# A change to a kernel

A Trainium2 kernel in raw Bass. Each change is traced through the code before it is run; then its result is given, and at the end why.

## The inputs

From the reference program:

~~~python
kernel_name = 'mk_adaln_ffn_d1_seqx_r4_8b305b'
~~~

The reference program's inputs, by name, type and shape:

~~~text
x: float32 [128, 64, 1024]
cond_128: float32 [128, 128]
L0_cond_W0: float32 [128, 128]
L0_cond_b0: float32 [128]
L0_cond_W1: float32 [128, 128]
L0_cond_b1: float32 [128]
L0_cond_W2: float32 [128, 8]
L0_cond_b2: float32 [8]
L0_cond_weight: float32 [8, 64, 64, 1]
L0_cond_bias_k: float32 [8, 64]
L0_ffn_base_W: float32 [1024, 1024]
L0_ffn_router_W: float32 [8, 1024]
L0_ffn_lora_A: float32 [8, 1024, 16]
L0_ffn_lora_B: float32 [8, 16, 1024]
~~~

## The kernel

This version passes the check below. Parts that the changes do not touch are left out, as marked.

~~~python
import concourse.bass as bass
from concourse import mybir
from contextlib import ExitStack
def adaln_ffn_kernel(nc, x, params, mix_t, bias_k, base_t, side, lora_b, out):
    f32, f32r = mybir.dt.float32, mybir.dt.float32r
    ALU, ACT, AX = mybir.AluOpType, mybir.ActivationFunctionType, mybir.AxisListType
    B, C, D = x.shape
    P = 128
    PAR = P // C
    NT = B // PAR
    NP = NT // 2
    K = bias_k.shape[0]
    E, R, _ = lora_b.shape
    ER = E * R
    SD = ER + E
    BANK = 512
    HALF = 4
    WP = 2
# ... lines 19 to 22 left out
    B11, B21, T3, T1, T2, T4, B22 = range(7)
    BLOCK = HALF * BANK
# ... lines 25 to 28 left out
    A11, A12, A22, S3, S2, S1, S4 = range(7)
    x_t = x.rearrange("(t b) c d -> t (b c) d", b=PAR)
    x_rows = x.rearrange("(p b) (c s) d -> p s (b c) d", b=2 * PAR, s=2)
    out_rows = out.rearrange("(p b) (c s) d -> p s (b c) d", b=2 * PAR, s=2)
    bias_dram = nc.dram_tensor("bias_rows", [2, B * CP], f32)
    ctx = ExitStack()
    with ctx:
        def sem(name):
            return ctx.enter_context(nc.semaphore(name))
        top = [16512]
        def place(name, cols, dt=f32, parts=P):
            at = top[0]
            top[0] += -(-cols * 4 // 32) * 32
            return at, nc.alloc_sbuf_tensor_at(name, [parts, cols], dt, offset=at)
        def over(name, cols, at, dt=f32, parts=P):
            return nc.alloc_sbuf_tensor_at(name, [parts, cols], dt, offset=at)
        w_hi_at, w_hi = place("w_hi", WCOLS, f32r)
        w_lo_at, w_lo = place("w_lo", WCOLS, f32r)
        _, lb_hi = place("lb_hi", D, f32r)
        lb_lo_at, lb_lo = place("lb_lo", D, f32r)
        x_sb = [place(f"x_sb{m}", D)[1] for m in range(2)]
        ya_at, ya = place("ya", 4 * BANK)
# ... lines 51 to 53 left out
        for n, o in enumerate(("a11", "a12", "a22", "s3", "s2", "s1", "s4")):
            at, hi = place(f"{o}_hi", BANK, f32r)
# ... lines 56 to 58 left out
        out_at, out_sb = [], []
# ... lines 60 to 70 left out
        _, mid_hi = place("mid_hi", P, f32r)
        _, mid_lo = place("mid_lo", P, f32r)
# ... lines 73 to 91 left out
        earlier = earlier2[:, :].rearrange("p (a b) -> p a b", a=E)
# ... lines 93 to 98 left out
        a21_lo = over("a21_lo", BANK, s2_at, f32r)
        c_raw = w_raw[:, T3 * BLOCK:(T3 + 1) * BLOCK]
        d_raw = w_raw[:, B22 * BLOCK:(B22 + 1) * BLOCK]
        mlp_at = op_at[A12]
        PCOLS = params.shape[1]
        mlp = over("mlp", PCOLS, mlp_at)
        cond_t, w0_sb, w1_sb = (mlp[:, n * P:(n + 1) * P] for n in range(3))
        w2_sb = mlp[:, 3 * P:3 * P + K]
        b0_sb, b1_sb = (mlp[:, 3 * P + K + n:3 * P + K + n + 1] for n in range(2))
        b2_sb = mlp[:, 3 * P + K + 2:3 * P + 2 * K + 2]
        h1, h2 = (over(f"h{n}", P, mlp_at + (3 + n) * P * 4 + 256) for n in range(2))
        scaled = over("scaled", C * K, u2_at)
        pick_half = over("pick_half", 2 * PAR * C, ya_at + 2 * PAR * P * 4)
        hot = over("hot", BANK, ya_at + 3 * BANK * 4, f32r)
        parity = over("parity", P, ya_at + 2 * BANK * 4)
        parity2 = over("parity2", PAR, ya_at + (2 * BANK + P) * 4)
        own_tile = over("own_tile", NT, ya_at + (2 * BANK + 2 * P) * 4)
        att_spread = over("att_spread", NT * K, p1_at)
# ... lines 117 to 123 stand in the diff
        pb = ctx.enter_context(nc.psum_tensor("pb", [P, 2 * BANK], f32))
        pc = ctx.enter_context(nc.psum_tensor("pc", [P, BANK], f32))
# ... lines 126 to 132 stand in the diff
        SLOG = slice(LEAD + BANK + ER, LEAD + BANK + SD)
        SALL = slice(LEAD + BANK, LEAD + BANK + SD)
        params_in, mix_i_in, bk_in, side_in, lb_in = (sem(n) for n in (
            "params_in", "mix_i_in", "bk_in", "side_in", "lb_in"))
        a_in, b_in, c_in, d_in, t1_in = (sem(n) for n in ("a_in", "b_in", "c_in", "d_in", "t1_in"))
        neg_b11_set, neg_b22_set, neg_t3_set, neg_t2_set = (sem(n) for n in (
            "neg_b11_set", "neg_b22_set", "neg_t3_set", "neg_t2_set"))
        zeros_set, consts_set, pick_set = sem("zeros_set"), sem("consts_set"), sem("pick_set")
        mlp_mm, mlp_act, att_step, att_exp = sem("mlp_mm"), sem("mlp_act"), sem("att_step"), sem("att_exp")
        att_tr, att_t_ready, bias_mm, bias_ready, bias_out = (sem(n) for n in (
            "att_tr", "att_t_ready", "bias_mm", "bias_ready", "bias_out"))
        att_bc_mm, scaled_set, summed_set, bias_bc_mm, bias_set = (sem(n) for n in (
            "att_bc_mm", "scaled_set", "summed_set", "bias_bc_mm", "bias_set"))
# ... lines 146 to 151 left out
        spread_set, att_rows_mm, att_rows_set = sem("spread_set"), sem("att_rows_mm"), sem("att_rows_set")
# ... lines 153 to 156 left out
        out_stored = [[sem(f"out_stored{k}{s}") for s in range(2)] for k in range(2)]
        mixed, y_ready = sem("mixed"), sem("y_ready")
        p1_mm, p2_mm, p7_mm, p6_mm, p5_mm, p4_mm, p3_mm = (sem(f"p{n}_mm") for n in (1, 2, 7, 6, 5, 4, 3))
        op_mm = {A11: p1_mm, A12: p2_mm, S3: p7_mm, S2: p6_mm, S1: p5_mm, A22: p4_mm, S4: p3_mm}
# ... lines 161 to 165 left out
        op_lo_set = [sem(f"op_lo_set{n}") for n in range(7)]
# ... lines 167 to 169 left out
        route_step, exps_ready, side_b_kept = sem("route_step"), sem("exps_ready"), sem("side_b_kept")
        mid_tr, mid_hi_ready, mid_lo_ready = sem("mid_tr"), sem("mid_hi_ready"), sem("mid_lo_ready")
        up11_mm, up12_mm, up21_mm, up22_mm = (sem(f"up{n}_mm") for n in (11, 12, 21, 22))
        out11_p12, out11_up, out12_done = sem("out11_p12"), sem("out11_up"), sem("out12_done")
        out21_p74, out21_up = sem("out21_p74"), sem("out21_up")
# ... lines 175 to 180 stand in the diff
            return isinstance(p, int) and p == NP - 1
        def plain(p):
            return isinstance(p, int) and p < 2
        def opening(p):
            return isinstance(p, int) and p == 2
        def mixes_after(p):
            return not (isinstance(p, int) and p >= NP - 2)
        def over_pairs(eng, first_pair, second_pair, body):
# ... lines 189 to 192 left out
            with eng.Fori(2, NP // 2 - 1) as i:
                for k in range(2):
                    body(i * 2 + k, k)
            for p in range(NP - 2, NP):
                body(p, p % 2)
        def w_piece(blk, n):
            at = blk * BLOCK + n * BLOCK // WP
# ... lines 200 to 204 left out
        def y_block(h, s):
            at = (2 * h + s) * BANK
# ... lines 207 to 212 left out
        def _(sp):
            sp.dma_start(mlp[:, :], params).then_inc(params_in, 16)
            sp.dma_start(mix_i[:, :], mix_t).then_inc(mix_i_in, 16)
            sp.dma_start(bk_sb[:, :], bias_k).then_inc(bk_in, 16)
            sp.dma_start(a_raw, base_t[0, :, :]).then_inc(a_in, 16)
            sp.dma_start(x_sb[0][:, :], x_t[0, :, :]).then_inc(x_in[0], 16)
            sp.dma_start(w_raw[W_SIDE], side).then_inc(side_in, 16)
            sp.dma_start(x_sb[1][:, :], x_t[1, :, :]).then_inc(x_in[1], 16)
            sp.dma_start(b_raw, base_t[2, :, :]).then_inc(b_in, 16)
            sp.dma_start(c_raw, base_t[1, :, :]).then_inc(c_in, 16)
            sp.dma_start(d_raw, base_t[3, :, :]).then_inc(d_in, 16)
            sp.dma_start(lb_raw[:, :], lora_b.rearrange("e r d -> (e r) d")).then_inc(lb_in, 16)
            sp.dma_start(w_raw[w_block(T1)], base_t[1, :, :]).then_inc(t1_in, 16)
            def next_x(n):
                for m in range(2):
                    sp.wait_ge(mixed, 4 * n + m - 1)
                    sp.dma_start(x_sb[m][:, :], x_t[2 * n + m, :, :]).then_inc(x_in[m], 16)
            def next_bias(n):
                for m in range(2):
                    sp.wait_ge(y_ready, 4 * n + m - 1)
# ... lines 233 to 235 left out
            def load_residual(p, k):
                for s in range(2):
                    if not (isinstance(p, int) and p < 2):
                        sp.wait_ge(out_stored[k][s], 8 * (p - k))
                    sp.dma_start(out_sb[k][s][:, :], x_rows[p, s, :, :]).then_inc(res_in[k][s], 16)
            next_x(1)
            sp.wait_ge(bias_out, 16)
# ... lines 243 to 254 left out
            def store(p, k):
                if plain(p):
                    sp.wait_ge(plain_out, 4 * p + 2)
                else:
                    sp.wait_ge(out11_up, p - 1)
                    sp.wait_ge(out12_done, p - 1)
                sp.dma_start(out_rows[p, 0, :, :], out_sb[k][0][:, :]).then_inc(out_stored[k][0], 16)
                if plain(p):
                    sp.wait_ge(plain_out, 4 * p + 4)
                else:
                    sp.wait_ge(out21_up, p - 1)
# ... lines 266 to 278 stand in the diff
            nc.gpsimd.memset(earlier, 1.0).then_inc(zeros_set, 1)
            pool.wait_ge(zeros_set, 2)
            nc.gpsimd.affine_select(out=ident[:, :], in_=ident[:, :], compare_op=ALU.not_equal, fill=1.0,
# ... lines 282 to 289 stand in the diff
            for n in range(WP):
                pool.wait_ge(w_hi_set[B11], n + 1)
                nc.gpsimd.tensor_tensor(w_lo[w_piece(B11, n)], w_raw[w_piece(T2, n)],
                                        w_hi[w_piece(B11, n)].bitcast(f32), ALU.subtract).then_inc(w_lo_set[B11], 1)
            def add_to(blk, of, done):
                nc.gpsimd.dma_start(w_raw[w_block(blk)], neg[of][:, :], accum_op=ALU.add).then_inc(done, 16)
# ... lines 296 to 298 left out
            def sum_s2(n):
# ... lines 300 to 303 left out
                else:
                    pool.wait_ge(op_lo_set[S2], n - 2)
                nc.gpsimd.tensor_tensor(s2[:, :], y_block(0, 1), y_block(1, 1), ALU.add).then_inc(s2_set, 1)
            def sums_s1_s4(n):
                pool.wait_ge(s2_set, n - 1)
                if not opening(n):
                    pool.wait_ge(op_lo_set[S1], n - 2)
                    if not last(n):
                        pool.wait_ge(summed_set, 2 * n + 4)
                nc.gpsimd.tensor_tensor(s1[:, :], s2[:, :], y_block(0, 0), ALU.add).then_inc(s1_set, 1)
                pool.wait_ge(op_lo_set[A12], n + 1)
                nc.gpsimd.tensor_tensor(y_block(1, 0), y_block(1, 0), s2[:, :], ALU.subtract).then_inc(s4_set, 1)
            def add_u2(p, k):
                pool.wait_ge(u2_ready, p - 1)
                pool.wait_ge(out22_p7, p - 1)
                for s, half, done in ((1, 1, u2_in22), (0, 1, u2_in12), (1, 0, u2_in21)):
                    pool.wait_ge(res_in[k][s], 8 * (p - k) + 16)
                    o = out_sb[k][s][:, half * BANK:(half + 1) * BANK]
                    nc.gpsimd.tensor_tensor(o, o, u2[:, :], ALU.add).then_inc(done, 1)
# ... lines 323 to 329 left out
            def second_pair():
                pool.wait_ge(w_lo_set[B11], WP)
# ... lines 332 to 347 left out
        @block.tensor
        def _(pe):
            def keep_warm(times):
                for _ in range(times):
# ... lines 352 to 376 stand in the diff
                if h == 0 and j == 0:
                    pe.wait_ge(x_in[m], 16 * n + 16)
                    pe.wait_ge(mix_set[m], PAR * n + PAR)
                if j == 0 and not (first(n) and h == 0):
                    pe.wait_ge(y_ready, 4 * n + q - 1)
                c = h * HALF + j
                mm = nc.tensor.matmul(y_ps[q % 2][:, j * P:(j + 1) * P], x_sb[m][:, c * P:(c + 1) * P],
                                      mix_w[m][:, :], start=True, stop=True)
                if j == HALF - 1:
                    mm.then_inc(mixed, 1)
# ... lines 387 to 395 stand in the diff
                pe.wait_ge(op_hi_set[o], count)
                pe.wait_ge(op_lo_set[o], count)
            def wait_block(p, blk, j):
                if opening(p) and j % (HALF // WP) == 0:
                    pe.wait_ge(w_lo_set[blk], j // (HALF // WP) + 1)
            def product(o, blk, to, j, begin):
                at = blk * BLOCK + j * BANK
                for n, (y, w) in enumerate(SPLITS):
                    mm = nc.tensor.matmul(to[:, 0:BANK], y[o][:, j * P:(j + 1) * P], w[:, at:at + BANK],
                                          start=(begin and j == 0 and n == 0), stop=(j == HALF - 1 and n == 2),
                                          skip_group_check=True)
                return mm
            def product_with_side(o, blk, to, j, half, begin):
                at = blk * BLOCK + j * BANK
                side = SIDE0 + (half * HALF + j) * SD
                for n, (y, w) in enumerate(SPLITS):
                    start, stop = (begin and j == 0 and n == 0), (j == HALF - 1 and n == 2)
                    nc.tensor.matmul(to[:, LEAD:BANK], y[o][:, j * P:(j + 1) * P], w[:, at:at + HEAD],
                                     start=start, stop=stop, skip_group_check=True)
                    tail = bass.AP(w[:, :].tensor, at + HEAD, [[WCOLS, P], [side - at - HEAD, 2], [1, SD]])
                    mm = nc.tensor.matmul(to[:, BANK:BANK + 2 * SD].rearrange("p (a n) -> p a n", a=2),
                                          y[o][:, j * P:(j + 1) * P], tail, start=start, stop=stop,
                                          skip_group_check=True)
# ... lines 419 to 423 left out
            def plain_head(y, w, start, stop, blk, to, j):
                at = blk * BLOCK + j * BANK
                nc.tensor.matmul(to[:, LEAD:BANK], y, w[:, at:at + HEAD], start=start, stop=stop,
                                 skip_group_check=True)
            def plain_tail(y, w, start, stop, blk, to, j, half):
                at = blk * BLOCK + j * BANK
                side = SIDE0 + (half * HALF + j) * SD
                tail = bass.AP(w[:, :].tensor, at + HEAD, [[WCOLS, P], [side - at - HEAD, 2], [1, SD]])
                return nc.tensor.matmul(to[:, BANK:BANK + 2 * SD].rearrange("p (a n) -> p a n", a=2), y, tail,
                                        start=start, stop=stop, skip_group_check=True)
            def plain_with_side(hi, lo, blk, to, j, half, begin):
                for y, w, start, stop in plain_splits(hi, lo, j, begin):
                    plain_head(y, w, start, stop, blk, to, j)
                    mm = plain_tail(y, w, start, stop, blk, to, j, half)
                return mm
            def first_product():
                hi, lo = op_hi[A11], op_lo[A11]
                passes = [list(plain_splits(hi, lo, j, True)) for j in range(HALF)]
                pe.wait_ge(a11_first_set, 1)
                pe.wait_ge(op_hi_set[A11], 1)
                pe.wait_ge(w_hi_set[B11], WP)
                pe.wait_ge(side_hi_set, 1)
# ... lines 446 to 459 stand in the diff
            def plain_product(hi, lo, high_w, low_w, to, j, begin):
                cols = slice(j * BANK, (j + 1) * BANK)
                for n, (y, w) in enumerate(((hi, high_w), (hi, low_w), (lo, high_w))):
                    mm = nc.tensor.matmul(to[:, 0:BANK], y[:, j * P:(j + 1) * P], w[:, cols],
                                          start=(begin and j == 0 and n == 0), stop=(j == HALF - 1 and n == 2),
                                          skip_group_check=True)
                return mm
            def transpose_mid(t, to=pd):
                pe.wait_ge(route_step, ROUTE * t + ROUTE)
                nc.tensor.transpose(to[:, 0:P], mid[:, :], ident[:, :]).then_inc(mid_tr, 1)
            def wait_mid(t):
                pe.wait_ge(mid_hi_ready, t + 1)
                pe.wait_ge(mid_lo_ready, t + 1)
            def up(half, to, begin, done):
                cols = slice(half * BANK, (half + 1) * BANK)
                for n, (m, w) in enumerate(((mid_hi, lb_hi), (mid_hi, lb_lo), (mid_lo, lb_hi))):
                    mm = nc.tensor.matmul(to[:, :], m[:, :], w[:, cols], start=(begin and n == 0), stop=(n == 2),
                                          skip_group_check=True)
                mm.then_inc(done, 1)
            def plain_up_base(half, to):
                for m, w in ((mid_hi, lb_hi), (mid_hi, lb_lo), (mid_lo, lb_hi)):
                    at = half * BANK
                    nc.tensor.matmul(to[:, LEAD:BANK], m[:, :], w[:, at:at + HEAD], start=False, stop=True,
                                     skip_group_check=True)
# ... lines 484 to 486 left out
            def plain_pair(p):
# ... lines 488 to 491 left out
                def wait_low(done, j):
                    if first(p) and j % (HALF // WP) == 0:
                        pe.wait_ge(done, j // (HALF // WP) + 1)
                if first(p):
                    first_product()
                    pe.wait_ge(bk_in, 16)
                    pe.wait_ge(bias_set, 2)
                    nc.tensor.matmul(bias_ps, att_t[:, :], bk_sb[:, :], start=True, stop=True).then_inc(bias_mm, 1)
# ... lines 500 to 502 left out
                else:
                    wait_operand(A11, p)
# ... lines 505 to 535 left out
                for j in range(HALF):
                    wait_low(w_lo_set[B22], j)
# ... lines 538 to 552 left out
                transpose_mid(2 * p + 1, pc)
                for j in range(HALF):
                    mm = plain_product(*a22, *b22, pd, j, False)
                mm.then_inc(p4_mm, 1)
                wait_mid(2 * p + 1)
                plain_up_base(0, pb)
                up(1, pd, False, plain_up)
            def closing(p):
                wait_operand(A22, p)
                pe.wait_ge(out22_p7, p - 1)
                for j in range(HALF):
                    mm = product_with_side(A22, T4, pb, j, 1, False)
                    if j == HALF - 1:
                        mm.then_inc(p4_mm, 1)
                    if j == 2:
                        pe.wait_ge(u2_ready, p - 1)
                        transpose_mid(2 * p)
                wait_mid(2 * p)
                up(0, pd, True, up11_mm)
                pe.wait_ge(y_ready, 4 * NP)
                up(1, y_ps[1], True, up12_mm)
                wait_operand(S1, p)
                pe.wait_ge(out22_up, p - 2)
                for j in range(HALF):
                    mm = product(S1, T1, pc, j, True)
                    if j == HALF - 1:
# ... lines 579 to 597 stand in the diff
                        mix_chunk(p + 1, q, j)
                wait_operand(A11, p)
                if opening(p):
                    pe.wait_ge(plain_out, 5)
                else:
                    pe.wait_ge(out11_p12, p - 2)
                pe.wait_ge(route_step, 2 * ROUTE * p - ROUTE)
                for j in range(HALF):
                    mm = product_with_side(A11, B11, pa, j, 0, True)
# ... lines 607 to 609 left out
                    if j == 1 and not opening(p):
                        pe.wait_ge(out11_up, p - 2)
                        transpose_mid(2 * p - 1)
                if not opening(p):
                    wait_mid(2 * p - 1)
                    up(0, pd, True, up21_mm)
                    pe.wait_ge(out12_done, p - 2)
# ... lines 617 to 640 left out
                else:
                    pe.wait_ge(out21_up, p - 2)
# ... lines 643 to 652 left out
                if not opening(p):
                    pe.wait_ge(out22_up, p - 2)
# ... lines 655 to 669 left out
                up(0, pd, True, up11_mm)
                wait_operand(S4, p)
                pe.wait_ge(out22_p5, p - 1)
                for j in range(HALF):
                    mm = product(S4, B22, pc, j, False)
                mm.then_inc(p3_mm, 1)
                up(1, pc, False, up12_mm)
            over_pairs(pe, lambda: plain_pair(0), lambda: plain_pair(1), body)
        @block.scalar
        def _(act):
            nc.scalar.activation(warm[:, :], nc.const_aps.tensor(0.0, (P, 1)), ACT.Gelu)
            def take_hi(blk, n):
                nc.scalar.activation(w_hi[w_piece(blk, n)], w_raw[w_piece(T4 if blk == B21 else blk, n)],
                                     ACT.Copy).then_inc(w_hi_set[blk], 1)
            def negate(blk, to, done):
                for n in range(WP):
                    nc.scalar.activation(neg[to][half_block(n)], w_raw[w_piece(blk, n)], ACT.Copy,
                                         scale=-1.0).then_inc(done, 1)
# ... lines 688 to 694 stand in the diff
                    rows = slice(b * C, (b + 1) * C)
                    dst = mix_w[m][rows, :].rearrange("i (s b c) -> i s b c", s=2, b=PAR)
                    nc.scalar.copy(dst[:, :, b, :], summed[m][rows, :].rearrange("i (s c) -> i s c", s=2)
                                   ).then_inc(mix_set[m], 1)
            act.wait_ge(params_in, 16)
            act.wait_ge(mlp_mm, 1)
            nc.scalar.activation(h1[:, :], mlp_ps[1][:, 0:P], ACT.Gelu, bias=b0_sb).then_inc(mlp_act, 1)
            act.wait_ge(mlp_mm, 2)
            nc.scalar.activation(h2[:, :], mlp_ps[0][:, 0:P], ACT.Gelu, bias=b1_sb).then_inc(mlp_act, 1)
            nc.scalar.activation(warm[:, :], nc.const_aps.tensor(0.0, (P, 1)), ACT.Exp)
            act.wait_ge(att_step, 2)
            nc.scalar.activation(exps[:, :], att[:, :], ACT.Exp, bias=att_nm[:, :],
                                 accum_out=att_sum[:, :]).then_inc(att_exp, 1)
            act.wait_ge(att_tr, 1)
# ... lines 709 to 716 stand in the diff
            for m in range(2):
                nc.scalar.copy(bias_sb[m][:, :].rearrange("p (s b c) -> p b s c", s=2, b=PAR),
                               bias_bc[:, m * P:(m + 1) * P].rearrange("p (b s c) -> p b s c", s=2, b=PAR)
                               ).then_inc(bias_set, 1)
            place_mix(0, 1)
            act.wait_ge(side_in, 16)
            nc.scalar.activation(w_hi[W_SIDE], w_raw[W_SIDE], ACT.Copy).then_inc(side_hi_set, 1)
            def first_a11_high(m, done):
                act.wait_ge(y_ready, m + 1)
                cols = (slice(None), slice(None), m, slice(None))
                nc.scalar.activation(op_hi[A11][:, :].rearrange("p (j m r) -> p j m r", j=HALF, m=2)[cols],
                                     y_block(0, 0).rearrange("p (j m r) -> p j m r", j=HALF, m=2)[cols],
                                     ACT.Copy).then_inc(done, 1)
# ... lines 730 to 735 left out
            def split_high(o, p, set_by, count):
# ... lines 737 to 742 left out
                nc.scalar.activation(op_hi[o][:, :], OPERAND[o], ACT.Copy).then_inc(op_hi_set[o], 1)
# ... lines 744 to 746 left out
            def split_mid(t, up_done, count, of=pd):
                act.wait_ge(mid_tr, t + 1)
                if up_done is not None:
                    act.wait_ge(up_done, count)
                nc.scalar.activation(mid_hi[:, :], of[:, 0:P], ACT.Copy).then_inc(mid_hi_ready, 1)
            def keep_p1(p):
# ... lines 753 to 756 left out
                nc.scalar.activation(p1[:, :], pa[:, LEAD:LEAD + BANK + SD], ACT.Copy).then_inc(p1_kept, 1)
            def split_a21(p):
# ... lines 759 to 761 left out
                nc.scalar.activation(a21_hi[:, :], y_block(0, 1), ACT.Copy).then_inc(a21_hi_set, 1)
            def first_pair():
# ... lines 764 to 766 left out
                act.wait_ge(att_rows_mm, 1)
                nc.scalar.copy(att_rows[:, :], pb[:, BANK:]).then_inc(att_rows_set, 1)
# ... lines 769 to 788 left out
                nc.scalar.activation(lb_hi[:, :], lb_raw[:, :], ACT.Copy).then_inc(lb_hi_set, 1)
# ... lines 790 to 821 left out
            def body(p, k):
# ... lines 823 to 830 left out
                split_high(S4, p, s4_set, p - 1)
# ... lines 832 to 835 left out
                if not last(p):
                    split_high(A11, p + 1, y_ready, 4 * p + 6)
                    split_high(S3, p + 1, s3_set, p)
                if opening(p):
                    split_mid(2 * p, plain_up, 8)
                else:
                    split_mid(2 * p, up22_mm, p - 2)
                if not last(p):
                    split_high(A12, p + 1, y_ready, 4 * p + 8)
                if mixes_after(p):
                    for m in range(2):
                        place_mix(p + 2, m)
# ... lines 848 to 853 stand in the diff
                dve.wait_ge(w_hi_set[blk], n + 1)
                nc.vector.tensor_tensor(w_lo[w_piece(blk, n)], w_raw[w_piece(T4 if blk == B21 else blk, n)],
                                        w_hi[w_piece(blk, n)].bitcast(f32), ALU.subtract).then_inc(w_lo_set[blk], 1)
            def scale_mix(n, m, to):
                dve.wait_ge(summed_set, 2 * n + m)
                nc.vector.tensor_tensor(to[:, :].rearrange("p (c k) -> p c k", k=K),
                                        mix_i[:, :].rearrange("p (c k) -> p c k", k=K),
                                        att_rows[:, bass.ts(2 * n + m, K)].unsqueeze(1).broadcast_to([P, C, K]),
                                        ALU.mult).then_inc(scaled_set, 1)
            def sum_mix(n, m, of):
                dve.wait_ge(scaled_set, 2 * n + m + 1)
                if not first(n):
                    dve.wait_ge(mix_set[m], PAR * n)
                nc.vector.tensor_reduce(summed[m][:, :], of[:, :].rearrange("p (c k) -> p c k", k=K), AX.X,
                                        ALU.add).then_inc(summed_set, 1)
            dve.wait_ge(consts_set, 1)
            nc.vector.tensor_copy(hot[:, :].rearrange("j (b p) -> j b p", b=2 * PAR),
                                  ident[:, 0:2 * PAR].unsqueeze(2).broadcast_to([P, 2 * PAR, P])).then_inc(hot_set, 1)
            nc.vector.tensor_copy(pick_half[:, :].rearrange("j (b p) -> j b p", b=2 * PAR),
                                  ident[:, 0:2 * PAR].unsqueeze(2).broadcast_to([P, 2 * PAR, C])).then_inc(pick_set, 1)
            by_tile = ident[:, :].rearrange("j (t b) -> j t b", b=PAR)
            nc.vector.tensor_reduce(parity2[:, :], by_tile.rearrange("j t b -> j b t"), AX.X, ALU.add
                                    ).then_inc(pick_set, 1)
            nc.vector.tensor_reduce(own_tile[:, :], by_tile, AX.X, ALU.add).then_inc(pick_set, 1)
            dve.wait_ge(pick_set, 2)
            nc.vector.tensor_copy(parity[:, :].rearrange("j (b i) -> j b i", b=PAR),
                                  parity2[:, :].unsqueeze(2).broadcast_to([P, PAR, C])).then_inc(pick_set, 1)
            dve.wait_ge(mlp_mm, 3)
            dve.wait_ge(params_in, 16)
            nc.vector.tensor_tensor(att[:, :], mlp_ps[1][:, 0:K], b2_sb, ALU.add).then_inc(att_step, 1)
            dve.wait_ge(att_step, 1)
            nc.vector.tensor_reduce(att_nm[:, :], att[:, :], AX.X, ALU.max, negate=True).then_inc(att_step, 1)
            dve.wait_ge(att_exp, 1)
            nc.vector.reciprocal(att_sum[:, :], att_sum[:, :]).then_inc(att_step, 1)
# ... lines 888 to 911 stand in the diff
                if h == 0 and not first(n):
                    dve.wait_ge(bias_in[m], 16 * n)
                    dve.wait_ge(op_lo_set[A11], n)
                    if isinstance(n, int) and n < 3:
                        dve.wait_ge(a21_lo_set, n)
                    else:
                        dve.wait_ge(s1_set, n - 2)
                        dve.wait_ge(op_lo_set[S3], n - 2)
                if h == 1 and not first(n):
                    dve.wait_ge(op_lo_set[A22], n)
                    if isinstance(n, int) and n < 3:
                        dve.wait_ge(op_lo_set[A12], n)
                    else:
                        dve.wait_ge(op_lo_set[S4], n - 2)
                to = ya[:, 2 * h * BANK:2 * (h + 1) * BANK].rearrange("p (s j m r) -> p j s m r", s=2, j=HALF, m=2)
                nc.vector.tensor_tensor(to[:, :, :, m, :],
                                        y_ps[q % 2][:, :].rearrange("p (j s r) -> p j s r", j=HALF, s=2),
                                        bias_sb[m][:, :].rearrange("p (s r) -> p s r", s=2).unsqueeze(1).broadcast_to(
                                            [P, HALF, 2, C]),
                                        ALU.add).then_inc(y_ready, 1)
            def split_low(o, p):
                if o == A11 and first(p):
                    dve.wait_ge(a11_first_set, 1)
                dve.wait_ge(op_hi_set[o], p - 1 if o in (S3, S2, S1, S4) else p + 1)
                nc.vector.tensor_tensor(op_lo[o][:, :], OPERAND[o], op_hi[o][:, :].bitcast(f32),
                                        ALU.subtract).then_inc(op_lo_set[o], 1)
# ... lines 938 to 941 left out
            def route_choice(t):
# ... lines 943 to 947 left out
                nc.vector.tensor_tensor(beats[:, :, E:2 * E], ties, earlier, ALU.mult).then_inc(route_step, 1)
                dve.wait_ge(route_step, ROUTE * t + 5)
                nc.vector.tensor_reduce(rank[:, :], beats, AX.X, ALU.add).then_inc(route_step, 1)
                dve.wait_ge(route_step, ROUTE * t + 6)
                nc.vector.tensor_scalar(chosen[:, :], rank[:, :], float(TOP), None, ALU.is_lt).then_inc(route_step, 1)
            def route_weigh(t, raw):
                dve.wait_ge(route_step, ROUTE * t + 7)
                dve.wait_ge(exps_ready, t + 1)
                nc.vector.tensor_tensor(picked[:, :], exps[:, :], chosen[:, :], ALU.mult).then_inc(route_step, 1)
                dve.wait_ge(route_step, ROUTE * t + 8)
                nc.vector.tensor_reduce(total[:, :], picked[:, :], AX.X, ALU.add).then_inc(route_step, 1)
# ... lines 959 to 961 left out
                nc.vector.tensor_scalar(gate[:, :], picked[:, :], inv_total[:, :], SCALING,
                                        ALU.mult, ALU.mult).then_inc(route_step, 1)
# ... lines 964 to 966 left out
                nc.vector.tensor_tensor(mid[:, :].rearrange("p (e r) -> p e r", e=E),
                                        raw.rearrange("p (e r) -> p e r", e=E),
                                        gate[:, :].unsqueeze(2).broadcast_to([P, E, R]),
                                        ALU.mult).then_inc(route_step, 1)
            def split_mid(t, of=pd):
                dve.wait_ge(mid_hi_ready, t + 1)
                nc.vector.tensor_tensor(mid_lo[:, :], of[:, 0:P], mid_hi[:, :].bitcast(f32),
                                        ALU.subtract).then_inc(mid_lo_ready, 1)
            def add_into(k, s, half, src, done):
                o = out_sb[k][s][:, half * BANK:(half + 1) * BANK]
                nc.vector.tensor_tensor(o, src, o, ALU.add).then_inc(done, 1)
            def finish_out12(p, k):
                dve.wait_ge(up12_mm, p - 1)
                dve.wait_ge(u2_in12, p - 1)
                add_into(k, 0, 1, pc[:, :], out12_done)
            def finish_odd(p, k):
                dve.wait_ge(up21_mm, p - 1)
                dve.wait_ge(out21_p74, p - 1)
                add_into(k, 1, 0, pd[:, :], out21_up)
                dve.wait_ge(up22_mm, p - 1)
                dve.wait_ge(out22_p5, p - 1)
                add_into(k, 1, 1, pc[:, :], out22_up)
            def add_side_b(p):
                dve.wait_ge(p4_mm, p + 1)
                nc.vector.tensor_tensor(side_b[:, :], pb[:, SALL], p1[:, BANK:], ALU.add).then_inc(side_b_kept, 1)
# ... lines 992 to 999 left out
            def make_u2(p):
# ... lines 1001 to 1006 left out
                nc.vector.tensor_tensor(u2[:, :], pd[:, :], p1[:, 0:BANK], ALU.add).then_inc(u2_ready, 1)
# ... lines 1008 to 1010 left out
            def add_p5(p, k):
                dve.wait_ge(p5_mm, p - 1)
                dve.wait_ge(u2_in22, p - 1)
                add_into(k, 1, 1, pc[:, :], out22_p5)
            def add_up11_p74(p, k):
                dve.wait_ge(up11_mm, p - 1)
                dve.wait_ge(out11_p12, p - 1)
                add_into(k, 0, 0, pd[:, :], out11_up)
                dve.wait_ge(u2_in21, p - 1)
                add_into(k, 1, 0, pb[:, BASE], out21_p74)
# ... lines 1021 to 1026 left out
                    scale_mix(n, m, scaled)
                    sum_mix(n, m, scaled)
            def plain_add(p, s):
                dve.wait_ge(res_in[p][s], 16)
                dve.wait_ge(plain_up, 4 * p + 2 * s + 2)
# ... lines 1032 to 1038 stand in the diff
                split_a21(0)
                for n in range(WP):
                    take_lo(B21, n)
                add_bias(0, 2)
                add_bias(0, 3)
# ... lines 1044 to 1052 left out
                route_logits(0, pa[:, SLOG])
                route_choice(0)
                route_weigh(0, pa[:, SMID])
# ... lines 1056 to 1078 left out
            def second_pair():
# ... lines 1080 to 1091 left out
                route_logits(3, pb[:, SLOG])
                route_choice(3)
                route_weigh(3, pb[:, SMID])
                split_mid(2)
                add_bias(2, 1)
                split_low(A11, 2)
# ... lines 1098 to 1101 left out
                split_mid(3, pc)
                split_low(A12, 2)
                dve.wait_ge(neg_t2_set, WP)
                for n in range(WP):
                    take_lo(T2, n)
                plain_add(1, 1)
            def closing(p, k):
                add_side_b(p)
                add_up11_p74(p, k)
                split_mid(2 * p + 1, y_ps[0])
                add_p5(p, k)
                dve.wait_ge(u2_in12, p - 1)
                add_into(k, 0, 1, pc[:, :], out12_p5)
                dve.wait_ge(up21_mm, p - 1)
                dve.wait_ge(out21_p74, p - 1)
                add_into(k, 1, 0, pd[:, :], out21_up)
# ... lines 1118 to 1126 stand in the diff
                if not opening(p):
                    finish_out12(p - 1, 1 - k)
                split_low(S2, p)
                if not opening(p):
                    split_mid(2 * p - 1)
# ... lines 1132 to 1137 left out
                split_low(S4, p)
# ... lines 1139 to 1141 left out
                if mixes:
                    dve.wait_ge(op_lo_set[S1], p - 1)
# ... lines 1144 to 1175 left out
def lay_out(np, x, cond_128, L0_cond_W0, L0_cond_b0, L0_cond_W1, L0_cond_b1, L0_cond_W2, L0_cond_b2, L0_cond_weight,
            L0_cond_bias_k, L0_ffn_base_W, L0_ffn_router_W, L0_ffn_lora_A, L0_ffn_lora_B):
    P = 128
    K, C = L0_cond_bias_k.shape
    D = L0_ffn_base_W.shape[0]
# ... lines 1181 to 1203 left out
~~~

## The check

Each version is built for the chip and then run in the instruction-level simulator with its race detector on. The run must end, and the outputs must be finite and agree with the reference within bounds. A version can fail by a data race, a semaphore race, a deadlock, NaN or inf, wrong values, a read of memory that it has not written, or a refusal by the build. The simulator fills memory that was never written with NaN and refuses most reads of bytes that still belong to an earlier tile.

## Change 1, to the kernel above

~~~diff
--- before.py
+++ after.py
@@ -117,7 +117,7 @@
         att_t = over("att_t", B, mid_at, parts=K)
         bk_sb = over("bk_sb", C, mid_at + 512, parts=K)
         bias_rows = over("bias_rows_sb", C, mid_at + 768)
-        bias_parts = over("bias_parts", 2 * PAR * C, ya_at, parts=K)
+        bias_parts = over("bias_parts", 2 * PAR * C, ya_at)
         att, att_n, att_nm, att_sum = (over(f"att{n}", c, mid_at + 1024 + n * 32) for n, c in enumerate(
             (K, K, 1, 1)))
         pa = ctx.enter_context(nc.psum_tensor("pa", [P, 2 * BANK], f32))
@@ -126,7 +126,7 @@
         pd = ctx.enter_context(nc.psum_tensor("pd", [P, BANK], f32))
         y_ps = [ctx.enter_context(nc.psum_tensor(f"y_ps{h}", [P, BANK], f32)) for h in range(2)]
         mlp_ps = y_ps
-        att_bc = pc[:, 0:2 * K]
+        att_bc = [pc[:, m * P:m * P + K] for m in range(2)]
         bias_ps, bias_bc = pd[:, 0:C], pd[:, C:C + 2 * PAR * C]
         BASE = slice(LEAD, LEAD + BANK)
         SMID = slice(LEAD + BANK, LEAD + BANK + ER)
@@ -175,6 +175,7 @@
         out12_p5 = sem("out12_p5")
         out22_p7, out22_p5, out22_up = sem("out22_p7"), sem("out22_p5"), sem("out22_up")
         ROUTE = 12
+        QUARTERS = (slice(0, BANK // 2), slice(BANK // 2, BANK))
         def first(p):
             return isinstance(p, int) and p == 0
         def last(p):
@@ -266,13 +267,17 @@
                     sp.wait_ge(out22_up, p - 1)
                 sp.dma_start(out_rows[p, 1, :, :], out_sb[k][1][:, :]).then_inc(out_stored[k][1], 16)
             over_pairs(sp, lambda: None, lambda: body(1, 1), body)
-            for s, half, done in ((0, 0, out11_up), (1, 0, out21_up), (1, 1, out22_up), (0, 1, out12_done)):
+            for s, half, done in ((0, 0, out11_up), (1, 0, out21_up), (1, 1, out22_up)):
                 cols = slice(half * BANK, (half + 1) * BANK)
                 sp.wait_ge(done, NP - 2)
                 sp.dma_start(out_rows[NP - 1, s, :, cols], out_sb[1][s][:, cols]).then_inc(out_stored[1][s], 16)
-            for k in range(2):
-                for s in range(2):
-                    sp.wait_ge(out_stored[k][s], 16 * (NP // 2) + 16 * k)
+            cols = slice(BANK, BANK + BANK // 2)
+            sp.wait_ge(out12_done, NP - 2)
+            sp.dma_start(out_rows[NP - 1, 0, :, cols], out_sb[1][0][:, cols]).then_inc(out_stored[1][0], 16)
+            for s in range(2):
+                sp.wait_ge(out_stored[0][s], 16 * (NP // 2))
+            sp.wait_ge(out_stored[1][1], 16 * (NP // 2) + 16)
+            sp.wait_ge(out_stored[1][0], 16 * (NP // 2) + 32)
         @block.gpsimd
         def _(pool):
             nc.gpsimd.memset(ident[:, :], 0.0).then_inc(zeros_set, 1)
@@ -282,8 +287,14 @@
                                     base=0, pattern=[[-1, P]], channel_multiplier=1).then_inc(consts_set, 1)
             nc.gpsimd.affine_select(out=earlier, in_=earlier, compare_op=ALU.is_gt, fill=0.0,
                                     base=0, pattern=[[1, E], [-1, E]], channel_multiplier=0).then_inc(consts_set, 1)
+            nc.gpsimd.memset(bias_parts[:, :], 0.0).then_inc(zeros_set, 1)
             for m in range(2):
                 nc.gpsimd.memset(mix_w[m][:, :], 0.0).then_inc(zeros_set, 1)
+            pool.wait_ge(pick_set, 3)
+            pool.wait_ge(att_step, 4)
+            nc.gpsimd.tensor_tensor(att_spread[:, :].rearrange("j (t k) -> j t k", k=K),
+                                    own_tile[:, :].unsqueeze(2).broadcast_to([P, NT, K]),
+                                    att_n[:, :].unsqueeze(1).broadcast_to([P, NT, K]), ALU.mult).then_inc(spread_set, 1)
             pool.wait_ge(a_in, 16)
             for n in range(WP):
                 nc.gpsimd.tensor_copy(w_hi[w_piece(B11, n)], w_raw[w_piece(T2, n)]).then_inc(w_hi_set[B11], 1)
@@ -352,25 +363,35 @@
                     nc.tensor.matmul(pb[:, 0:BANK], hot[:, 0:P], hot[:, :], start=True, stop=True)
             pe.wait_ge(hot_set, 1)
             pe.wait_ge(consts_set, 1)
+            copies = P // K
+            def copied(cols):
+                return cols.unsqueeze(1).broadcast_to([P, copies, K])
+            def copies_of(to):
+                return to.rearrange("p (a k) -> p a k", k=K)
             keep_warm(2)
             pe.wait_ge(params_in, 16)
             nc.tensor.matmul(mlp_ps[1][:, 0:P], w0_sb, cond_t, start=True, stop=True).then_inc(mlp_mm, 1)
-            keep_warm(1)
+            keep_warm(2)
             pe.wait_ge(mlp_act, 1)
             nc.tensor.matmul(mlp_ps[0][:, 0:P], w1_sb, h1[:, :], start=True, stop=True).then_inc(mlp_mm, 1)
-            keep_warm(1)
+            keep_warm(2)
             pe.wait_ge(mlp_act, 2)
-            nc.tensor.matmul(mlp_ps[1][:, 0:K], h2[:, :], w2_sb, start=True, stop=True).then_inc(mlp_mm, 1)
-            keep_warm(3)
+            nc.tensor.matmul(copies_of(mlp_ps[1][:, 0:P]), h2[:, :], copied(w2_sb), start=True, stop=True
+                             ).then_inc(mlp_mm, 1)
+            keep_warm(4)
             pe.wait_ge(att_step, 4)
             pe.wait_ge(pick_set, 1)
             for m in range(2):
-                nc.tensor.matmul(att_bc[:, m * K:(m + 1) * K], pick_half[:, m * P:(m + 1) * P], att_n[:, :],
-                                 start=True, stop=True).then_inc(att_bc_mm, 1)
+                nc.tensor.matmul(copies_of(pc[:, m * P:(m + 1) * P]), pick_half[:, m * P:(m + 1) * P],
+                                 copied(att_n[:, :]), start=True, stop=True).then_inc(att_bc_mm, 1)
             nc.tensor.transpose(mlp_ps[0][0:K, 0:B], att_n[:, :], ident[:, :]).then_inc(att_tr, 1)
-            keep_warm(2)
+            keep_warm(1)
+            pe.wait_ge(pick_set, 4)
+            pe.wait_ge(spread_set, 1)
+            nc.tensor.matmul(pb[:, BANK:], parity[:, :], att_spread[:, :], start=True, stop=True
+                             ).then_inc(att_rows_mm, 1)
             pe.wait_ge(bias_parts_set, 2 * PAR)
-            nc.tensor.matmul(bias_bc, nc.const_aps.tensor(1.0, (K, P)), bias_parts[:, :], start=True, stop=True
+            nc.tensor.matmul(bias_bc, nc.const_aps.tensor(1.0, (P, P)), bias_parts[:, :], start=True, stop=True
                              ).then_inc(bias_bc_mm, 1)
             def mix_chunk(n, q, j):
                 m, h = q % 2, q // 2
@@ -387,9 +408,7 @@
             for q in range(2):
                 for j in range(HALF):
                     mix_chunk(0, q, j)
-            pe.wait_ge(spread_set, 1)
-            nc.tensor.matmul(pb[:, BANK:], parity[:, :], att_spread[:, :], start=True, stop=True
-                             ).then_inc(att_rows_mm, 1)
+            keep_warm(2)
             SPLITS = ((op_hi, w_hi), (op_hi, w_lo), (op_lo, w_hi))
             def wait_operand(o, p):
                 count = p - 1 if o in (S3, S2, S1, S4) else p + 1
@@ -446,14 +465,14 @@
                 for j in range(HALF):
                     plain_head(*passes[j][0], B11, pa, j)
                     plain_tail(*passes[j][0], B11, pa, j, 0)
+                pe.wait_ge(op_lo_set[A11], 1)
+                for j in range(HALF):
+                    plain_head(*passes[j][2], B11, pa, j)
+                    plain_tail(*passes[j][2], B11, pa, j, 0)
                 for j in range(HALF):
                     if j % (HALF // WP) == 0:
                         pe.wait_ge(w_lo_set[B11], j // (HALF // WP) + 1)
                     plain_head(*passes[j][1], B11, pa, j)
-                pe.wait_ge(op_lo_set[A11], 1)
-                for j in range(HALF):
-                    plain_head(*passes[j][2], B11, pa, j)
-                    plain_tail(*passes[j][2], B11, pa, j, 0)
                 pe.wait_ge(side_lo_set, 1)
                 for j in range(HALF):
                     plain_tail(*passes[j][1], B11, pa, j, 0)
@@ -579,19 +598,25 @@
                         mm.then_inc(p5_mm, 1)
                     if j == 2:
                         transpose_mid(2 * p + 1, y_ps[0])
+                def p3_passes(j, cols, ends):
+                    at = B22 * BLOCK + j * BANK
+                    for n, (y, w) in enumerate(SPLITS):
+                        mm = nc.tensor.matmul(y_ps[1][:, cols], y[S4][:, j * P:(j + 1) * P],
+                                              w[:, at + cols.start:at + cols.stop], start=False,
+                                              stop=(ends and n == 2), skip_group_check=True)
+                    return mm
                 wait_operand(S4, p)
-                for j in range(HALF):
-                    mm = product(S4, B22, y_ps[1], j, False)
-                    if j == HALF - 1:
-                        mm.then_inc(p3_mm, 1)
-                    if j == 1:
-                        wait_mid(2 * p + 1)
-                        pe.wait_ge(out11_up, p - 1)
-                        up(0, pd, True, up21_mm)
-                    if j == 2:
-                        pe.wait_ge(out22_p5, p - 1)
-                        pe.wait_ge(out12_p5, 1)
-                        up(1, pc, True, up22_mm)
+                p3_passes(0, slice(0, BANK), False)
+                wait_mid(2 * p + 1)
+                pe.wait_ge(out11_up, p - 1)
+                up(0, pd, True, up21_mm)
+                p3_passes(1, slice(0, BANK), False)
+                pe.wait_ge(out22_p5, p - 1)
+                pe.wait_ge(out12_p5, 1)
+                up(1, pc, True, up22_mm)
+                for cols in QUARTERS:
+                    p3_passes(2, cols, False)
+                    p3_passes(3, cols, True).then_inc(p3_mm, 1)
             def body(p, k):
                 def mixed_in(q, j):
                     if not last(p):
@@ -688,7 +713,7 @@
             def place_mix(n, m):
                 act.wait_ge(summed_set, 2 * n + m + 1)
                 if first(n):
-                    act.wait_ge(zeros_set, 4)
+                    act.wait_ge(zeros_set, 5)
                 else:
                     act.wait_ge(mixed, 4 * n + m - 1)
                 for b in range(PAR):
@@ -709,8 +734,9 @@
             nc.scalar.copy(att_t[:, :], mlp_ps[0][0:K, 0:B]).then_inc(att_t_ready, 1)
             act.wait_ge(bk_in, 16)
             act.wait_ge(att_t_ready, 1)
+            act.wait_ge(zeros_set, 3)
             for b in range(2 * PAR):
-                nc.scalar.activation(bias_parts[:, b * C:(b + 1) * C], bk_sb[:, :], ACT.Copy,
+                nc.scalar.activation(bias_parts[0:K, b * C:(b + 1) * C], bk_sb[:, :], ACT.Copy,
                                      scale=att_t[:, b:b + 1]).then_inc(bias_parts_set, 1)
             place_mix(0, 0)
             act.wait_ge(bias_bc_mm, 1)
@@ -848,6 +874,9 @@
                 exponents(2 * p + 1)
             over_pairs(act, first_pair, second_pair, body)
             split_mid(2 * NP - 1, up12_mm, NP - 2, y_ps[0])
+            cols = slice(BANK + BANK // 2, 2 * BANK)
+            act.wait_ge(out12_done, NP - 1)
+            act.dma_start(out_rows[NP - 1, 0, :, cols], out_sb[1][0][:, cols]).then_inc(out_stored[1][0], 16)
         @block.vector
         def _(dve):
             def take_lo(blk, n):
@@ -888,24 +917,19 @@
             dve.wait_ge(att_step, 3)
             nc.vector.tensor_scalar(att_n[:, :], exps[:, :], att_sum[:, :], None, ALU.mult).then_inc(att_step, 1)
             dve.wait_ge(mix_i_in, 16)
-            dve.wait_ge(att_bc_mm, 2)
             for m in range(2):
+                dve.wait_ge(att_bc_mm, m + 1)
                 if m:
                     dve.wait_ge(summed_set, m)
                 nc.vector.tensor_tensor(scaled[:, :].rearrange("p (c k) -> p c k", k=K),
                                         mix_i[:, :].rearrange("p (c k) -> p c k", k=K),
-                                        att_bc[:, m * K:(m + 1) * K].unsqueeze(1).broadcast_to([P, C, K]),
+                                        att_bc[m].unsqueeze(1).broadcast_to([P, C, K]),
                                         ALU.mult).then_inc(scaled_set, 1)
                 sum_mix(0, m, scaled)
-            dve.wait_ge(pick_set, 4)
-            nc.vector.tensor_tensor(att_spread[:, :].rearrange("j (t k) -> j t k", k=K),
-                                    own_tile[:, :].unsqueeze(2).broadcast_to([P, NT, K]),
-                                    att_n[:, :].unsqueeze(1).broadcast_to([P, NT, K]), ALU.mult).then_inc(spread_set, 1)
             def low_side():
                 dve.wait_ge(side_hi_set, 1)
                 nc.vector.tensor_tensor(w_lo[W_SIDE], w_raw[W_SIDE], w_hi[W_SIDE].bitcast(f32),
                                         ALU.subtract).then_inc(side_lo_set, 1)
-            dve.wait_ge(bias_set, 2)
             def add_bias(n, q):
                 m, h = q % 2, q // 2
                 dve.wait_ge(mixed, 4 * n + q + 1)
@@ -1032,7 +1056,9 @@
                 add_into(p, s, 0, (pb if s else pa)[:, BASE], plain_out)
                 add_into(p, s, 1, (pd if s else pc)[:, :], plain_out)
             def first_pair():
+                dve.wait_ge(bias_set, 1)
                 add_bias(0, 0)
+                dve.wait_ge(bias_set, 2)
                 add_bias(0, 1)
                 split_low(A11, 0)
                 low_side()
@@ -1118,9 +1144,11 @@
                 dve.wait_ge(up22_mm, p - 1)
                 dve.wait_ge(out22_p5, p - 1)
                 add_into(k, 1, 1, pc[:, :], out22_up)
-                dve.wait_ge(p3_mm, p - 1)
                 dve.wait_ge(out12_p5, 1)
-                add_into(k, 0, 1, y_ps[1][:, :], out12_done)
+                for n, cols in enumerate(QUARTERS):
+                    dve.wait_ge(p3_mm, p - 1 + n)
+                    o = out_sb[k][0][:, BANK + cols.start:BANK + cols.stop]
+                    nc.vector.tensor_tensor(o, y_ps[1][:, cols], o, ALU.add).then_inc(out12_done, 1)
             def body(p, k):
                 mixing = not last(p)
                 mixes = mixes_after(p)
~~~

### Trace

1. The hunks in order.
 - `bias_parts` loses `parts=K`; it stays at `ya_at`.
 - `att_bc` becomes two windows of `pc`, 128 columns apart.
 - `QUARTERS` is new: columns 0..255 and 256..511.
 - SP tail: the last pair's `out12` store is cut, and the final `out_stored` waits are rewritten.
 - Pool: a memset of `bias_parts` (one more `zeros_set`), and `att_spread` moves here from DVE.
 - PE prologue: `copied`/`copies_of` matmuls, other `keep_warm` counts, the `att_rows` matmul earlier, and a ones operand of (P, P).
 - PE after the first chunks: `keep_warm(2)` replaces the `att_rows` matmul.
 - `first_product`: pass 2 goes ahead of pass 1.
 - PE `closing`: the S4 product into `y_ps[1]` is split by columns, with two `p3_mm` increments.
 - ACT: `zeros_set` 4 becomes 5, there is a wait for 3, writes go to `bias_parts[0:K]`, and a tail DMA is added.
 - DVE: `att_bc_mm` is waited per m, the `bias_set` waits are split, and `closing` ends with two half adds.

2. `bias_parts`: does the wider tile hit a neighbour, and is every row written? PAR*C = 128, so it has 256 columns, 1024 bytes from `ya_at`. `pick_half` starts at 2*PAR*P*4 bytes, which is at least 1024. Rows K..127 come from `nc.gpsimd.memset(bias_parts[:, :], 0.0)`. The `zeros_set` order on Pool is ident and earlier (1, 2), bias_parts (3), mix_w (4, 5). ACT waits for 3 before writing rows 0..K-1, and PE waits `bias_parts_set` 2*PAR, so it sees both. `place_mix` waiting for 5 covers both mix_w memsets. Zero rows times ones leave the sum unchanged.

3. `att_spread` on Pool. The increments of `pick_set` are pick_half 1, parity2 2, own_tile 3, parity 4, all by DVE, so 3 covers `own_tile`. `att_step` reaches 4 with `att_n`. Could Pool's new wait close a cycle? `att_step` 4 needs the mlp matmuls, ACT and DVE; DVE needs `consts_set`, which Pool has already issued. None of them needs `w_hi_set[B11]`, which Pool does later, so there is no cycle. Both operands are in SBUF, legal for Pool.

4. Who overwrites `own_tile`, `parity` and `hot` in ya? `add_bias(0, 2)` writes ya columns 1024..2047 and waits `mixed` 3. PE issues the att_rows matmul (after `spread_set`) and `keep_warm(2)` before the third chunk group, and the Trainium skill's TensorE page says matmuls complete in program order. The readers are finished by then. `keep_warm` writes `pb[:, 0:BANK]`, while ACT reads `pb[:, BANK:]`, which is another bank.

5. The replicated matmuls: att_spread has NT*K columns into one 512-column bank; `copies = P // K` gives P columns in total. `copied(w2_sb)` is a moving operand of [P, copies, K] with a zero step on a later dim, and its output covers `mlp_ps[1][:, 0:P]`, whose earlier reader, h1's activation, is closed by `mlp_act` 2. DVE still reads 0:K. Values agree.

6. `att_bc`. PE runs, for m = 0 then 1, a matmul into `pc[:, m * P:(m + 1) * P]` with `.then_inc(att_bc_mm, 1)`. DVE now waits `att_bc_mm` >= 1 and reads `att_bc[0]`, which is `pc[:, 0:K]`. `pc` is [P, BANK] f32, exactly one bank. What orders that read against PE's second matmul, which writes `pc[:, 128:256]`? PE waits only `att_step` 4 and `pick_set` 1 before the loop and nothing inside it. DVE waits for 1, not 2. The bytes are disjoint, but bank and all four quadrants are the same. The removed line `dve.wait_ge(att_bc_mm, 2)` was what kept the two engines apart. The Trainium skill's PSUM page says a TensorE write and a VectorE read in one bank and quadrant at once collide even at disjoint columns, and that guarding must go by bank and quadrant. This one is open.

7. Does the kernel elsewhere guard by bank? `bias_ps` is `pd[:, 0:C]` and `bias_bc` is `pd[:, C:...]`, disjoint bytes of one bank. Yet PE waits `bias_set` 2, ACT's reads of `bias_bc`, before writing `bias_ps`. That wait fits bank-level ordering; no printed byte conflict explains it.

8. `bias_set` split: `add_bias(0, 0)` reads `bias_sb[0]`, done at 1. It writes ya columns below 1024, over `bias_parts` and `pick_half`. `bias_set` 1 follows `bias_bc_mm`, hence the matmul that read `bias_parts` and the earlier ones on `pick_half`. `bias_set` 2 comes before `add_bias(0, 1)`. Sound.

9. `first_product`: pass 2 waits `op_lo_set[A11]`, which DVE gives by `split_low(A11, 0)` without needing `w_lo`. Pass 0 alone opens the group, and sums commute apart from rounding. No cycle.

10. `closing`, p = NP-1. Earlier pairs 2..NP-2 give NP-3 increments of `p3_mm`, so the first half's increment makes NP-2, which is p-1, and the second makes NP-1. DVE's waits p-1+n match. Sums: `up(1, y_ps[1], True, ...)` clears and writes the bank, then j = 0 and 1 add over all columns, and j = 2 and 3 per half. Complete.

11. The same place by bank: at `p3_mm` = NP-2 DVE reads `y_ps[1][:, 0:256]`, while PE goes straight on with `p3_passes(2, slice(256, 512), False)` into the same bank. PE has no wait between the two `QUARTERS` trips, and DVE none for the second half before its first add. Six matmuls can overlap the first add. This is a second unordered pair of step 6's kind, and here the overlap is the purpose of the split.

12. Tail stores. `out12_done` is NP-3 before closing, then NP-2 (columns 512..767, stored by SP) and NP-1 (768..1023, stored by ACT). For `out_stored[1][0]` there are NP/2-1 full stores plus three partial ones: 16*(NP/2) + 32, as waited. `out_stored[1][1]` has two partial ones: +16. `out_stored[0][s]`: 16*(NP/2). The last residual load waits 8*(NP-2) = 16*(NP/2-1), and the partial stores come only after it. The shared semaphore is read at its full total, so no semaphore race.

13. Weighing: counts, values and initialisation hold. What remains is two PE-write against DVE-read pairs in one bank with no order: `pc` in the prologue, met first, and `y_ps[1]` in `closing`. Both are unordered on every schedule. The forecast is a data race of the bank-conflict kind, first at `pc`. The doubt is whether the detector judges by bank or by bytes; by bytes nothing found would fail.

Verdict before the run: it fails with a data race (chance of passing: 36 in 100).

### Result

The version failed with a data race.

~~~text
PsumBankConflict: PSUM bank conflict (core 0): DVE READ(pc) and the earlier PE WRITE(pc) both use PSUM bank 4, partitions 0-31, and nothing orders them: the earlier instruction is PE instruction #15 and engine DVE is only synchronized with PE instructions through #14.
Prior Instruction I-596 :  PE Matmult out=[dt.float32@pc_set+128:[[512, 128], [1, 128]]] in=[dt.float32@att1_125_set:[[8, 128], [0, 16], [1, 8]], dt.float32@pick_half_114_set+128:[[256, 128], [1, 128]]] start_tensor_calc=True stop_tensor_calc=True tile_size=(128, 128) tile_position=(0, 0)  update:S[att_bc_mm]++1
Current Instruction I-2814 : DVE TensorTensor wait:S[att_bc_mm]>=1 out=[dt.float32@scaled_113_set:[[512, 128], [1, 512]]] in=[dt.float32@mix_i_100_set:[[512, 128], [1, 512]], dt.float32@pc_set:[[512, 128], [0, 64], [1, 8]]] op=AluOpType.mult  update:S[scaled_set]++1
~~~

## Trying a fix

Step 6 found this: DVE I-2814, released by `att_bc_mm` >= 1, reads `pc` while PE I-596 (instruction #15, DVE synchronized through #14) may write `pc` at +128, both in bank 4. Step 11's `y_ps[1]` pair is the same slip, so both reads wait for their bank's last write.

~~~diff
--- before.py
+++ after.py
@@ -919,5 +919,5 @@
             dve.wait_ge(mix_i_in, 16)
             for m in range(2):
-                dve.wait_ge(att_bc_mm, m + 1)
+                dve.wait_ge(att_bc_mm, 2)
                 if m:
                     dve.wait_ge(summed_set, m)
@@ -1147,5 +1147,5 @@
                 dve.wait_ge(out12_p5, 1)
                 for n, cols in enumerate(QUARTERS):
-                    dve.wait_ge(p3_mm, p - 1 + n)
+                    dve.wait_ge(p3_mm, p)
                     o = out_sb[k][0][:, BANK + cols.start:BANK + cols.stop]
                     nc.vector.tensor_tensor(o, y_ps[1][:, cols], o, ALU.add).then_inc(out12_done, 1)
~~~

Both `att_bc` matmuls finish before DVE reads `pc`. In `closing`, p = NP-1 and `p3_mm` totals NP-3 + 2 = NP-1, so waiting for p covers both halves and can be met. PE needs neither DVE read to reach those increments, so no cycle appears. The replicated matmuls, Pool's `att_spread` and the split stores stay. The remaining risk is a fault hidden behind the first, perhaps against a left-out line; the printed orders look sound. Chance of passing: 85 in 100.

The patched version passed the check.

The pass confirms that the two waits are enough together; neither was run alone, and nothing was run on a chip. The patch cures the fault. "Their bank's last write" is too wide: `product(S1, T1, pc, j, True)` writes `pc` again later, and the wait covers the two `att_bc` matmuls. Given up are the first multiply's start at `att_bc_mm` 1 and the first half add's overlap with PE's second half. The split adds and stores stay.

## Why change 1 failed

The rule that decides the case is that order is needed per bank and partition quadrant, as the message and the Trainium skill's PSUM page say. Before the change, `dve.wait_ge(att_bc_mm, 2)` put both matmuls before the read, and a single `p3_mm` increment after the last S4 matmul guarded `y_ps[1]`.

A chip is exposed too: by that page an overlap raises `PSUM_COLLISION` and mostly returns wrong data. Whether the two overlap in time on a chip is not run.

The trace in hindsight. The forecast before the first run was right, and step 6 decided it. Step 13's doubt whether the detector judges "by bank or by bytes" is settled: by bank.

Step 9's claim that pass 0 opens the group rests on `plain_splits`, whose body is left out.

Step 11's second pair was not reached by the failing run; a report there is likely, not run. Its six later matmuls recount as two j times three passes. The patched version orders that pair by `dve.wait_ge(p3_mm, p)`, so its pass does not show what the check would have said with the `pc` wait alone mended.

To carry over. When a change lets VectorE start on the first of several matmul results, check each matmul still to come: it must write another PSUM bank or other partition quadrants, or a wait must order it before or after the read. Disjoint columns of one bank are not enough.
